# A change to a kernel

A Trainium2 kernel in Tile. Each change is traced through the code before it is run; then its result is given, and at the end why.

## The inputs

From the reference program:

~~~python
kernel_name = 'mk_adaln_ffn_d1_seqx_r4_c95fc1'
~~~

The reference program's inputs, by name, type and shape:

~~~text
x: float32 [32, 64, 1024]
itok_B_8_3872: int32 [32]
L0_cond_log_dt: float32 [64]
L0_cond_C: float32 [64, 64, 2]
L0_cond_log_A_real: float32 [64, 64]
L0_cond_A_imag: float32 [64, 64]
L0_cond_D: float32 [64]
L0_ffn_gate_qweight: int32 [128, 2752]
L0_ffn_gate_scales: float16 [8, 2752]
L0_ffn_gate_zeros: int32 [8, 344]
L0_ffn_up_qweight: int32 [128, 2752]
L0_ffn_up_scales: float16 [8, 2752]
L0_ffn_up_zeros: int32 [8, 344]
L0_ffn_down_qweight: int32 [344, 1024]
L0_ffn_down_scales: float16 [22, 1024]
L0_ffn_down_zeros: int32 [22, 128]
~~~

## The kernel

This version passes the check below. Parts that the changes do not touch are left out, as marked.

~~~python
from contextlib import ExitStack, nullcontext
import numpy as np
import concourse.bass as bass
import concourse.tile as tile
from concourse import mybir
from concourse._compat import with_exitstack
F32 = mybir.dt.float32
F16 = mybir.dt.float16
F8 = mybir.dt.float8e4
I32 = mybir.dt.int32
I8 = mybir.dt.int8
U8 = mybir.dt.uint8
AF = mybir.ActivationFunctionType
ALU = mybir.AluOpType
SIZE = {F32: 4, I32: 4, F16: 2}
PSUM = bass.MemoryType.PSUM
DRAM = bass.MemoryType.DRAM
B, H, L, N = 32, 64, 1024, 64
INTER = 2752
GH, GI = 8, 22
NT = 43
GU_CHUNKS = [(0, 512), (512, 512), (1024, 512), (1536, 512), (2048, 512), (2560, 192)]
KSCALE = 64.0
# ... lines 24 to 32 stand in the diff
LN2_LO = -2.12194440e-4
TWO_PI = 6.283185307179586
EXPM1 = (0.00139338, 0.00836325, 0.04166646, 0.16666577, 0.5, 1.0)
def split_bits(v, *bits):
    parts = []
    for b in bits:
        e = np.floor(np.log2(abs(v)))
        q = 2.0 ** (e - b + 1)
        p = np.floor(v / q) * q
        parts.append(float(p))
        v -= p
    return parts + [float(np.float32(v))]
C1, C2, C3 = split_bits(TWO_PI, 8, 8)
NCONST = 108
def shape_constants():
    c = np.zeros((128, NCONST), np.float32)
    c[:, 0:32] = np.arange(32)
    c[:, 32:64] = 32 * np.arange(32)
    c[:64, 64], c[64:, 64] = 0.0, -0.25
    c[:64, 65], c[64:, 65] = -0.25, 0.0
    c[:64, 66], c[64:, 66] = 2.0, -2.0
    c[:, 76] = 1.0
    c[:, 68:76] = np.arange(128)[:, None] + 128 * np.arange(8)[None, :]
    return c
def head_coefficients(nc, side, co, temp, prm, sgn, h0, nh):
    t = lambda n=1: temp([128, n, nh], F32) if n > 1 else temp([128, nh], F32)
    ts, tt, stt = nc.vector.tensor_scalar, nc.vector.tensor_tensor, nc.vector.scalar_tensor_tensor
    gt, gs = side.tensor_tensor, side.tensor_scalar
    hs = slice(h0, h0 + nh)
    wide = lambda a: a.unsqueeze(1).to_broadcast([128, 2, nh])
    def expm1_parts(x):
        n = x.shape[1] if len(x.shape) == 3 else 1
        k, r, q, p2 = t(n), t(n), t(n), t(n)
        ts(k, x, LOG2E, MAGIC, ALU.mult, ALU.add)
        ts(k, k, -MAGIC, None, ALU.add)
        stt(r, k, -LN2_HI, x, ALU.mult, ALU.add)
        stt(r, k, -LN2_LO, r, ALU.mult, ALU.add)
        ts(p2.bitcast(I32), k, 127.0, 8388608.0, ALU.add, ALU.mult)
        ts(q, r, EXPM1[0], None, ALU.mult)
        for c in EXPM1[1:]:
            stt(q, q, c, r, ALU.add, ALU.mult)
        return q, p2
    ex = t(2)
    ts(ex, prm[:, 0:2, hs], -87.0, 88.0, ALU.max, ALU.min)
    q, p2 = expm1_parts(ex)
    stt(ex, q, 1.0, p2, ALU.add, ALU.mult)
    ea, dt = ex[:, 0], ex[:, 1]
    aim, c2 = prm[:, 2, hs], prm[:, 3:5, hs]
    na, wh, wl = (co[k][:, hs] for k in ("na", "wh", "wl"))
    w, m = t(), t()
    stt(na, ea, -1.0, dt, ALU.mult, ALU.mult)
    tt(w, aim, dt, ALU.mult)
    yield
    ts(wh, w, 1.0 / TWO_PI, MAGIC / 8192.0, ALU.mult, ALU.add)
    ts(wh, wh, -MAGIC / 8192.0, None, ALU.add)
    stt(wl, wh, -C1, w, ALU.mult, ALU.add)
    stt(wl, wh, -C2, wl, ALU.mult, ALU.add)
    stt(wl, wh, -C3, wl, ALU.mult, ALU.add)
    ts(m, wh, MAGIC, -MAGIC, ALU.add, ALU.add)
    tt(wh, wh, m, ALU.subtract)
    ts(wl, wl, 1.0 / TWO_PI, None, ALU.mult)
    fr, sn, sh = t(), t(), t()
    tt(fr, wh, wl, ALU.add)
    ts(fr, fr, 0.5, -0.5, ALU.min, ALU.max)
    a2, m2, d, p, q2, wri, sd, wa, wb = t(), t(), t(), t(2), t(2), t(2), t(2), t(2), t(2)
    gt(a2, ea, ea, ALU.mult)
    gt(m2, aim, aim, ALU.mult)
    gt(d, a2, m2, ALU.add)
    gt(p, c2, wide(ea), ALU.mult)
    gt(q2, c2, wide(aim), ALU.mult)
    gt(wri[:, 0], q2[:, 1], p[:, 0], ALU.subtract)
    gt(wri[:, 1], q2[:, 0], p[:, 1], ALU.add)
    yield
    nc.scalar.activation(sh, fr, AF.Sin, scale=3.1415925)
    nc.scalar.activation(sn, fr, AF.Sin, scale=6.283185)
    nc.vector.reciprocal(d, d)
    gs(sd[:, 0], d, sgn, None, ALU.mult)
# ... lines 110 to 114 left out
    ts(x2, na, -87.0, None, ALU.max)
    q, p2 = expm1_parts(x2)
    em, e = t(), t()
    tt(em, q, p2, ALU.mult)
    stt(e, q, 1.0, p2, ALU.add, ALU.mult)
    stt(em, p2, -1.0, em, ALU.add, ALU.add)
    cm, n0, n1 = t(), t(), t()
    stt(cm, sh, -2.0, sh, ALU.mult, ALU.mult)
    stt(n0, cm, 1.0, em, ALU.add, ALU.mult)
    tt(n1, e, sn, ALU.mult)
    tt(n0, n0, cm, ALU.add)
    ab = co["ab"][:, :, hs]
    tt(wa, wa, wide(n0), ALU.mult)
    tt(wb, wb, wide(n1), ALU.mult)
    tt(ab[:, 0], wa[:, 0], wb[:, 0], ALU.add)
    tt(ab[:, 1], wa[:, 1], wb[:, 1], ALU.subtract)
    yield
def decay_tables(nc, pool, co, cst, h0):
    xd = pool.tile([128, 8, 64], F32, name=f"xd{h0 // 8}", bufs=1, tag=f"xd{h0 // 8 % 4}")
    for h in range(8):
        nc.scalar.activation(xd[:, h, :], cst[:, 0:64], AF.Exp, scale=co["na"][:, h0 + h:h0 + h + 1])
    return xd
def decay_tables_wide(nc, pool, co, cst, h0, nh):
    xd = pool.tile([128, nh, 64], F32, name=f"xw{nh}")
    for h in range(0, nh, 8):
        nc.gpsimd.tensor_tensor(
            xd[:, h:h + 8], co["na"][:, h0 + h:h0 + h + 8].unsqueeze(2).to_broadcast([128, 8, 64]),
            cst[:, 0:64].unsqueeze(1).to_broadcast([128, 8, 64]), ALU.mult)
    yield
    nc.scalar.activation(xd, xd, AF.Exp)
    yield [xd[:, h:h + 8] for h in range(0, nh, 8)]
def phase_tables(nc, side, pool, co, cst, h0, nh):
    ts, tt, stt = nc.vector.tensor_scalar, nc.vector.tensor_tensor, nc.vector.scalar_tensor_tensor
    hs = slice(h0, h0 + nh)
    idx = cst[:, 0:64].unsqueeze(1).to_broadcast([128, nh, 64])
    per = lambda a, n: a[:, hs].unsqueeze(2).to_broadcast([128, nh, n])
    t = lambda name, n: pool.tile([128, nh, n], F32, name=name)
    off1, off2 = cst[:, 64:65], cst[:, 65:66]
    ph, pl = t("ph", 64), t("pl", 64)
    tt(ph, per(co["wh"], 64), idx, ALU.mult)
    side.tensor_tensor(pl, per(co["wl"], 64), idx, ALU.mult)
    r1, r2 = t("r1", 64), t("r2", 32)
    ts(r1, ph, off1, MAGIC, ALU.add, ALU.add)
    ts(r2, ph[:, :, 32:], off2, MAGIC, ALU.add, ALU.add)
    stt(r1, r1, MAGIC, ph, ALU.subtract, ALU.subtract)
    stt(r2, r2, MAGIC, ph[:, :, 32:], ALU.subtract, ALU.subtract)
    stt(r1, r1, off1, pl, ALU.subtract, ALU.subtract)
    stt(r2, r2, off2, pl[:, :, 32:], ALU.subtract, ALU.subtract)
    for r in (r1, r2):
        nc.scalar.activation(r, r, AF.Sin, scale=3.1415925)
    for r in (r1, r2):
        sq_op = nc.scalar.activation(r, r, AF.Square, scale=1.4142135623730951)
    return r1, r2, sq_op
def kernel_factors(nc, pool, co, xd, s1, s2, h0, nh):
    tt, stt = nc.vector.tensor_tensor, nc.vector.scalar_tensor_tensor
    per = lambda a: a[:, h0:h0 + nh].unsqueeze(2).to_broadcast([128, nh, 32])
    t = lambda name: pool.tile([128, 8, 32], F32, name=name, bufs=2)[:, :nh, :]
    e1, e2 = t("e1t"), t("e2t")
    stt(e2, s1[:, :, :32], 1.0, xd[:, :, :32], ALU.subtract, ALU.mult)
    stt(e1, s1[:, :, 32:], 1.0, per(co["ab"][:, 0]), ALU.subtract, ALU.mult)
    stt(s2, s2, 1.0, per(co["ab"][:, 1]), ALU.subtract, ALU.mult)
    tt(e1, e1, s2, ALU.add)
    last = tt(e1, e1, xd[:, :, 32:], ALU.mult)
    return e1, e2, last
class ScratchPool:
    def __init__(self, take):
        self.take = take
    def tile(self, shape, dtype, name):
        return self.take(shape, dtype, name)
class Core:
    def __init__(self, ctx, tc, io):
        self.tc, self.nc, self.io = tc, tc.nc, io
        pool = lambda name, **k: ctx.enter_context(tc.tile_pool(name=name, **k))
        self.keep = pool("keep", bufs=1)
        self.cv = pool("cv", bufs=2)
        self.fw = pool("fw", bufs=2)
# ... lines 191 to 211 stand in the diff
    def dve(self, ns):
        self.lag = max(-LAG_LIMIT, min(LAG_LIMIT, self.lag + ns))
# ... lines 214 to 220 stand in the diff
                n *= d
            size = n * SIZE[dt] // 2
            for sp in spaces:
                if sp[1] + size <= sp[0].shape[1]:
                    v = sp[0][:shape[0], sp[1]:sp[1] + size].bitcast(dt)
                    sp[1] += size
                    if len(shape) == 3:
                        v = v.rearrange("p (a b) -> p a b", b=shape[2])
                    return v
            raise ValueError(name)
        return take
    def after(self, key):
        return self.tc.issue_after(self.marks[key]) if key in self.marks else nullcontext()
    def mark(self, key, inst):
        self.marks[key] = inst.ins
    def load_params(self, take):
        nc, io = self.nc, self.io
        self.prm = take([128, 5, H], F32)
        nc.sync.dma_start(self.prm, io["prm"])
        self.cst = self.keep.tile([128, NCONST], F32, name="cst")
        nc.sync.dma_start(self.cst, io["cst"])
    def load_small(self):
        nc, io, take = self.nc, self.io, self.take
        self.lens = take([128, B], I32)
        nc.sync.dma_start(self.lens, io["lens"])
        self.sgu = take([128, NT, GH], F16)
        nc.sync.dma_start(self.sgu, io["sgu"])
        self.sdn = take([128, GH, GI], F16)
        nc.sync.dma_start(self.sdn, io["sdn"])
    def masks(self):
        nc = self.nc
        lf = self.take([128, B], F32)
        nc.vector.tensor_copy(lf, self.lens)
        self.mask = self.keep.tile([128, 8, B], F32, name="mask")
        nc.vector.tensor_tensor(
            self.mask,
            self.cst[:, 68:76].unsqueeze(2).to_broadcast([128, 8, B]),
            lf.unsqueeze(1).to_broadcast([128, 8, B]),
            ALU.is_lt,
        )
        nc.vector.tensor_scalar(self.mask, self.mask, 1.0 / KSCALE, None, ALU.mult)
    def scale_ratios(self, s16, nt, g, name, last_factor):
        nc, keep = self.nc, self.keep
        ratio = keep.tile([128, nt, g - 1], F32, name=name + "r")
        last = keep.tile([128, nt], F32, name=name + "l")
        s, z = self.take([128, nt, g], F32), self.take([128, nt, g], F32)
        nc.scalar.copy(s, s16)
        for t0, t1, p0, p1, f in last_factor:
            nc.scalar.mul(last[p0:p1, t0:t1], s[p0:p1, t0:t1, g - 1], f)
        nc.vector.tensor_scalar(z, s, 0.0, 2.0 ** -60, ALU.is_equal, ALU.mult)
        nc.vector.tensor_tensor(s, s, z, ALU.add)
        for t0 in range(0, nt, 11):
            t1 = min(nt, t0 + 11)
            nc.vector.reciprocal(z[:, t0:t1], s[:, t0:t1])
        nc.vector.tensor_tensor(ratio, s[:, :, : g - 1], z[:, :, 1:], ALU.mult)
# ... lines 276 to 283 stand in the diff
                             skip_group_check=True)
        kb = pool.tile([32, 2, 8, 32], F16, name="kb", bufs=2)[:, :, :nh, :]
        nc.scalar.activation(kb[:, 0], q, AF.Copy, scale=KSCALE)
        nc.vector.scalar_tensor_tensor(kb[:, 1], q, KSCALE, kb[:, 0], ALU.mult, ALU.subtract)
        for k in range(2):
            nc.sync.dma_start(self.kpad[h0:h0 + nh, k, 128:].rearrange("h (a b) -> a h b", b=32), kb[:, k])
        self.known.update(range(h0, h0 + nh))
    def taps(self, pool, h0):
        if h0 // 16 not in self.dm:
            dm = pool.tile([1, 16, 32], F32, name="dm") if h0 != 16 else self.take([1, 16, 32], F32)
            self.nc.sync.dma_start(dm, self.io["dpad"][:, h0:h0 + 16, :])
# ... lines 295 to 341 stand in the diff
        u = self.cv.tile([128, 8, 4, B], F32, name="u", bufs=1)
        nc.sync.dma_start(u, src)
        uh = self.cv.tile([128, 8, 4, B], F16, name="uh")
        ul = self.cv.tile([128, 8, 4, B], F16, name="ul")
        nc.vector.tensor_copy(uh, u)
        self.dve(600)
# ... lines 348 to 355 stand in the diff
        self.nc.sync.dma_start(
            t0, bass.AP(self.kpad.tensor, self.kpad.offset + h * 2304 + 1, ap=[[1, 128], [1152, 2], [1, L]])
        )
        return t0
# ... lines 360 to 377 stand in the diff
                    q[:, d:, h % 2, :], t0[:, lw, 128 * d:128 * d + 128], uu[:, 0:8 - d, h % 4, :],
                    start=(d == 0 and k == 0 and h % 2 == 0), stop=(d == 7 and k == 2 and h % 2 == 1),
                    skip_group_check=True,
                )
# ... lines 382 to 395 stand in the diff
    def conv(self, blk):
        for h in range(16):
            yield from self.conv_head(16 * blk + h)
    def unpack(self, src, zsrc, dst, rows, w):
        nc, up = self.nc, self.up
        ts = nc.vector.tensor_scalar
        p = up.tile([128, 512], I32, name="upk_p")[:rows, :w]
        nc.sync.dma_start(p, src)
# ... lines 404 to 410 stand in the diff
        ts(a[:, 0], p, LOW_NIBBLES, None, ALU.bitwise_and)
        ts(a[:, 1], p, 4, LOW_NIBBLES, ALU.logical_shift_right, ALU.bitwise_and)
        self.dve(UNPACK_SPLIT_NS * w / 512)
        yield
        minus = z.bitcast(I8)
        for j in range(8):
            q = a[:, j % 2].bitcast(U8).rearrange("p (c e b) -> p e c b", e=2, b=4)[:, :, :, j // 2]
            out = m[:, j, :].rearrange("p (c e) -> p e c", e=2)
            nc.vector.tensor_tensor(out, q, minus, ALU.add, saturate=False)
            self.dve(UNPACK_NIBBLE_NS * w / 512)
            if j % 2 == 1 and j < 7:
                yield
        nc.sync.dma_start(dst.rearrange("(r j) w -> r j w", j=8), m)
    def unpack_gu(self, which, w0, w):
        md = self.dram.tile([L, w], F8, name=f"m{which}{w0}")
        yield from self.unpack(
            self.io["qgu"][which, :, w0:w0 + w], self.io["zgu"][which, :, w0 // 8:(w0 + w) // 8], md, 128, w)
        load = lambda d, a, b: self.nc.sync.dma_start(d, md[:, a:b].rearrange("(g p) w -> p g w", p=128))
        full = min(w, 2688 - w0)
        load(self.wgu[which][w0 // 512], 0, full)
        if full < w:
            load(self.wmix[:, :, 64 * which:64 * which + 64], full, w)
    def unpack_dn(self, i, w0, w):
        rows = (128, 128, 88)[i]
        md = self.dram.tile([rows * 8, w], F8, name=f"md{i}_{w0}")
        yield from self.unpack(
            self.io["qdn"][128 * i:128 * i + rows, w0:w0 + w],
            self.io["zdn"][128 * i:128 * i + rows, w0 // 8:(w0 + w) // 8], md, rows, w)
        ng = rows * 8 // 128
        wd = self.wd[i][w0 // 512]
        self.nc.sync.dma_start(wd[:, 0:ng], md[:ng * 128, :].rearrange("(g p) w -> p g w", p=128))
# ... lines 442 to 550 stand in the diff
    def drain(gens):
        for u, ahead in zip(gens, gens[2:] + [None, None]):
            for n, _ in enumerate(u):
                if n == 1 and ahead is not None:
# ... lines 555 to 563 stand in the diff
    c.load_params(take)
    zero = take([H, 2, 128], F16)
    nc.gpsimd.memset(zero, 0.0)
    warm = take([128, 1], F32)
    nc.vector.memset(warm, 0.0)
    nc.scalar.activation(warm, warm, AF.Exp)
    co = c.co = {k: keep.tile([128, H], F32, name=k) for k in ("wh", "wl", "na")}
    co["ab"] = keep.tile([128, 2, H], F32, name="ab")
    steps = head_coefficients(nc, nc.vector, co, take, c.prm, c.cst[:, 66:67], 0, 32)
# ... lines 573 to 583 stand in the diff
    tables = ScratchPool(take)
# ... lines 585 to 653 stand in the diff
    A = np.asarray
    xt = A(x).transpose(2, 1, 0)
    C = A(L0_cond_C)
    log_dt = np.broadcast_to(A(L0_cond_log_dt)[None, :], (N, H))
    prm = np.stack([A(L0_cond_log_A_real).T, log_dt, A(L0_cond_A_imag).T, C[:, :, 0].T, C[:, :, 1].T], 1)
    dpad = np.zeros((1, H, 32), np.float32)
    dpad[0, :, 0] = A(L0_cond_D)
    gs, us, ds = A(L0_ffn_gate_scales), A(L0_ffn_up_scales), A(L0_ffn_down_scales)
    cols = np.concatenate([gs[:, :2688], us[:, :2688], gs[:, 2688:], us[:, 2688:]], 1)
    zgu = np.stack([A(L0_ffn_gate_zeros), A(L0_ffn_up_zeros)], 0)
    io = {
        "xT": xt,
        "xF": xt.reshape(8, 128, H, B)[:, ::-1].reshape(L, H, B),
        "prm": np.concatenate([prm, prm], 0),
        "cst": shape_constants(),
        "dpad": dpad,
        "lens": np.broadcast_to(A(itok_B_8_3872)[None, :], (128, B)),
        "sgu": cols.reshape(GH, NT, 128).transpose(2, 1, 0),
        "sdn": ds.reshape(GI, 8, 128).transpose(2, 1, 0),
        "zgu": np.repeat(zgu, 16, 1),
        "zdn": np.repeat(A(L0_ffn_down_zeros), 16, 0),
        "qgu": np.stack([A(L0_ffn_gate_qweight), A(L0_ffn_up_qweight)], 0),
        "qdn": A(L0_ffn_down_qweight),
    }
    return {k: np.ascontiguousarray(v) for k, v in io.items()}
def kernel(**inputs):
    import concourse.bacc as bacc
    from concourse.bass_utils import run_bass_kernel_spmd
    arrays = layout(**inputs)
    nc = bacc.Bacc("TRN2", target_bir_lowering=False, num_devices=1)
    io = {k: nc.dram_tensor(k, v.shape, mybir.dt.from_np(v.dtype), kind="ExternalInput").ap()
          for k, v in arrays.items()}
    io["out"] = nc.dram_tensor("out", (L, H * B), F32, kind="ExternalOutput").ap()
    with tile.TileContext(nc) as tc:
        tile_ssm_ffn(tc, io)
    r = run_bass_kernel_spmd(nc, [arrays], core_ids=[0])
    out = r.results[0]["out"].reshape(L, H, B)
    return np.ascontiguousarray(out.transpose(2, 1, 0))
~~~

## The check

Each version is built for the chip and then run in the instruction-level simulator with its race detector on. The run must end, and the outputs must be finite and agree with the reference within bounds. A version can fail by a data race, a semaphore race, a deadlock, NaN or inf, wrong values, a read of memory that it has not written, or a refusal by the build. The simulator fills memory that was never written with NaN and refuses most reads of bytes that still belong to an earlier tile. Tile gives a tile its slot at its first write; tiles of one tag take their slots in the order in which the code first writes them, while other ready work may be reordered; a deadlock over slots is found when the kernel is built.

## Change 1, to the kernel above

~~~diff
--- before.py
+++ after.py
@@ -24,9 +24,8 @@
 MAGIC = 12582912.0
 LOW_NIBBLES = 0x0F0F0F0F
 UNPACK_SPLIT_NS, UNPACK_NIBBLE_NS = 900, 600
-UNPACK_RATE, CONV1_RATE = 0.25, 0.4
-GU_SIDE_RATES, DN_SIDE_RATE = {1: 0.2, 2: 0.15}, 1.0
-CHAIN_LEAD = 1.34
+UNPACK_RATE, LATE_RATE = 0.3, 1.8
+CHAIN_LEAD = 2.0
 LAG_LIMIT = 3000.0
 LOG2E = 1.4426950408889634
 LN2_HI = 0.693359375
@@ -191,21 +190,22 @@
         self.up_stack = ctx.enter_context(ExitStack())
         self.up = self.up_stack.enter_context(tc.tile_pool(name="up", bufs=2, side="right"))
         self.dram = pool("dram", bufs=1, space=DRAM)
-        self.ps_ch = pool("ps_ch", bufs=6, space=PSUM)
-        self.ps_cv = pool("ps_cv", bufs=2, space=PSUM)
+        self.ps = pool("ps", bufs=4, space=PSUM)
         self.lag = 0.0
         self.kpad = self.dram.tile([H, 2, 1152], F16, name="kpad")
         self.dm, self.known = {}, set()
         self.marks = {}
-        self.sg, self.t0, self.us = {}, {}, {}
+        self.sg, self.t0, self.us, self.raw = {}, {}, {}, {}
         keep = self.keep
         self.wgu = [[keep.tile([128, GH, min(w, 2688 - w0)], F8, name=f"w{which}{w0}") for w0, w in GU_CHUNKS]
                     for which in range(2)]
         self.wmix = keep.tile([128, GH, 128], F8, name="wmix")
         self.x = [[keep.tile([128, 8, 512], F16, name=f"x{k}{b}") for k in "hl"] for b in range(2)]
-        self.ih = keep.tile([128, 21, 512], F16, name="ih")
-        self.il = keep.tile([128, 21, 512], F16, name="il")
-        self.ic = keep.tile([128, 512], F16, name="ic")
+        self.ihl = keep.tile([128, 21, 2, 512], F16, name="ihl")
+        self.ic = [keep.tile([128, 512], F16, name=f"ic{b}") for b in range(2)]
+        self.spill = self.dram.tile([21, 128, 2, 512], F16, name="spill")
+    def psum(self, name):
+        return self.ps.tile([128, 2, 512], F32, name=name, tag="ch")
     def pool_first(self, out, a, b, op):
         with self.tc.high_priority(offset=300):
             self.nc.gpsimd.tensor_tensor(out, a, b, op)
@@ -214,7 +214,8 @@
     def act(self, ns):
         self.lag = max(-LAG_LIMIT, min(LAG_LIMIT, self.lag - ns))
     def scratch(self, tiles):
-        spaces = [[t.rearrange("p g t -> p (g t)"), 0] for t in tiles]
+        spaces = [[t.rearrange("p g t -> p (g t)") if len(t.shape) == 3 else t.rearrange("p g k t -> p (g k t)"), 0]
+                  for t in tiles]
         def take(shape, dt, name=None):
             n = 1
             for d in shape[1:]:
@@ -276,8 +277,7 @@
         return ratio, last
     def make_kernel(self, pool, e1, e2, h0, nh):
         nc = self.nc
-        bank = dict(pool=self.ps_ch, tag="ch") if h0 < 16 else dict(pool=self.ps_cv, tag="cv")
-        q = bank["pool"].tile([32, 8, 32], F32, name="kq", tag=bank["tag"])[:, :nh, :]
+        q = self.psum("kq")[:32, 0, :32 * nh].rearrange("p (h n) -> p h n", n=32)
         nc.tensor.matmul(q, self.cst[0:1, 76:108], self.dm[h0 // 16][:, h0 % 16:h0 % 16 + nh], start=True, stop=False, skip_group_check=True)
         for h in range(nh):
             nc.tensor.matmul(q[:, h, :], e1[:, h, :], e2[:, h, :], start=False, stop=(h == nh - 1),
@@ -295,47 +295,54 @@
             self.dm[h0 // 16] = dm
     def group(self, pool, h0, nh, xd, tables=None):
         nc, co = self.nc, self.co
-        side = nc.vector if h0 < 16 else nc.gpsimd
+        side = nc.vector if h0 < 32 else nc.gpsimd
         self.taps(pool, h0)
-        with self.after({16: ("y", 4), 24: ("y", 7)}.get(h0)):
-            s1, s2, sq_op = phase_tables(nc, side, tables or pool, co, self.cst, h0, nh)
-        self.mark(f"sq{h0}", sq_op)
-        self.dve(2000)
+        s1, s2, sq_op = phase_tables(nc, side, tables or pool, co, self.cst, h0, nh)
+        self.mark(("sq", h0), sq_op)
+        self.dve(3900)
+        self.act(3000)
         yield
         e1, e2, last = kernel_factors(nc, pool, co, xd[:, h0 % 8:h0 % 8 + nh], s1, s2, h0, nh)
         self.mark(("e", h0), last)
-        self.dve(1000)
+        self.dve(2100)
         self.factors = e1, e2
         yield
         self.make_kernel(pool, e1, e2, h0, nh)
         yield
-    def groups(self, pool, starts):
-        if len(starts) == 4:
-            steps = decay_tables_wide(self.nc, pool, self.co, self.cst, starts[0], 32)
-            next(steps)
-            for _ in range(4):
-                yield
-            with self.after("act"):
-                xds = next(steps)
-        else:
-            with self.after("sq8"):
-                xds = [decay_tables(self.nc, pool, self.co, self.cst, h0) for h0 in starts]
+    def groups(self, pool, tables, starts):
+        steps = decay_tables_wide(self.nc, tables, self.co, self.cst, starts[0], 8 * len(starts))
+        next(steps)
+        for _ in range(4):
+            yield
+        with self.after("act"):
+            xds = next(steps)
         self.act(2000 * len(xds))
         yield
         for h0, xd in zip(starts, xds):
             yield from self.group(pool, h0, 8, xd)
-    def conv_fetch(self, h0):
-        src = self.io["xF"][:, h0:h0 + 4, :].rearrange("(c p) h b -> p c h b", p=128)
-        cut = lambda d: self.take([128, 8, 4 * B], d).rearrange("p c (h b) -> p c h b", b=B)
-        u, uh, ul = cut(F32), cut(F16), cut(F16)
-        self.nc.sync.dma_start(u, src)
-        return u, uh, ul
-    def conv_split(self, u, uh, ul):
-        with self.after("sq4"):
+    def conv_fetch(self, k):
+        src = self.io["xF"][:, 4 * k:4 * k + 4, :].rearrange("(c p) h b -> p c h b", p=128)
+        if k < 4:
+            self.raw[k] = [self.take([128, 32 * B], d) for d in (F32, F16, F16)]
+            raw = self.raw[k]
+        else:
+            raw = [self.raw[k - 4][0]]
+        u = [r.rearrange("p (c h b) -> p c h b", h=4, b=B) for r in raw]
+        self.nc.sync.dma_start(u[0], src)
+        if k >= 4:
+            u += [self.cv.tile([128, 8, 4, B], F16, name=n) for n in ("uh", "ul")]
+        self.us[k] = u
+    def conv_split(self, k, after):
+        u, uh, ul = self.us[k]
+        with self.after(after and ("sq", after)):
             self.nc.scalar.copy(uh, u)
-        with self.after(("e", 4)):
-            self.nc.vector.tensor_tensor(ul, u, uh, ALU.subtract)
-        return uh, ul
+        self.act(1000)
+        with self.after(after and ("e", after)):
+            if k < 4:
+                self.nc.vector.tensor_tensor(ul, u, uh, ALU.subtract)
+            else:
+                self.pool_first(ul, u, uh, ALU.subtract)
+        self.us[k] = uh, ul
     def conv_load(self, h0):
         nc = self.nc
         src = self.io["xF"][:, h0:h0 + 4, :].rearrange("(c p) h b -> p c h b", p=128)
@@ -348,8 +355,8 @@
         self.pool_first(ul, u, uh, ALU.subtract)
         return uh, ul
     def toeplitz(self, h):
-        if h < 8 or 11 <= h < 16:
-            j = h if h < 8 else h - 9
+        j = h % 11
+        if h < 32 and j < 8:
             t0 = self.wgu[j % 2][1 + j // 2].rearrange("p g w -> p (g w)").bitcast(F16).rearrange("p (k l) -> p k l", k=2)
         else:
             t0 = self.cv.tile([128, 2, L], F16, name="t0", bufs=3)
@@ -360,18 +367,17 @@
     def conv_head(self, hh):
         nc = self.nc
         h = hh % 16
-        for k in (hh, hh + 1):
-            if k // 4 not in self.us and k // 16 == hh // 16:
+        for k in range(hh, hh + 4):
+            if hh >= 32 and k // 4 not in self.us and k // 16 == hh // 16:
                 self.us[k // 4] = self.conv_load(4 * (k // 4))
-        for k in range(hh, hh + (5 if hh < 16 else 3)):
-            if k not in self.t0 and k // 16 == hh // 16 and k in self.known:
+        for k in range(hh, hh + (9 if hh < 32 else 3)):
+            if k not in self.t0 and k // 32 == hh // 32 and k in self.known:
                 self.t0[k] = self.toeplitz(k)
         uh, ul = self.us[hh // 4]
         t0 = self.t0[hh]
-        if h % 2 == 0:
-            bank, tag = (self.ps_ch, "ch") if hh < 16 else (self.ps_cv, "cv")
-            self.cq = bank.tile([128, 8, 2, B], F32, name="cq", tag=tag)
-        q = self.cq
+        if h % 4 == 0:
+            self.cq = self.psum("cq").rearrange("p k (c h b) -> p k c h b", h=2, b=B)
+        q = self.cq[:, h % 4 // 2]
         for d in range(8):
             for k, (lw, uu) in enumerate(((0, uh), (0, ul), (1, uh))):
                 nc.tensor.matmul(
@@ -382,14 +388,13 @@
             yield
         if h % 2 == 1:
             ts = slice(32 * (h - 1), 32 * (h + 1))
-            y = self.ys.pop(0) if hh < 16 else self.cv.tile([128, 8, 2, B], F32, name="y", bufs=1)
+            y = self.cv.tile([128, 8, 2, B], F32, name="y", bufs=2)
             yv = y.rearrange("p g h b -> p g (h b)")
             xh, xl = self.x[hh // 16 % 2]
             with self.tc.high_priority(offset=100), nullcontext():
-                self.mark(("y", hh // 2), nc.vector.tensor_tensor(
-                    y, q, self.mask.unsqueeze(2).to_broadcast([128, 8, 2, B]), ALU.mult))
+                nc.vector.tensor_tensor(y, q, self.mask.unsqueeze(2).to_broadcast([128, 8, 2, B]), ALU.mult)
                 nc.scalar.copy(xh[:, :, ts], yv)
-                split = nc.vector if hh == 15 else nc.gpsimd
+                split = nc.vector if hh % 32 == 31 else nc.gpsimd
                 split.tensor_tensor(xl[:, :, ts], yv, xh[:, :, ts], ALU.subtract)
             self.dve(660)
             self.act(570)
@@ -404,7 +409,7 @@
         z = up.tile([128, 2, 64], I32, name="upk_z")[:rows, :, :w // 8]
         nc.sync.dma_start(z[:, 0], zsrc)
         yield
-        a = up.tile([128, 2, 512], I32, name="upk_a")[:rows, :, :w]
+        a = up.tile([128, 2, 512], I32, name="upk_a", bufs=1)[:rows, :, :w]
         m = up.tile([128, 8, 512], F8, name="upk_m")[:rows, :, :w]
         ts(z[:, 1], z[:, 0], 4, None, ALU.logical_shift_right)
         ts(z, z, LOW_NIBBLES, -1, ALU.bitwise_and, ALU.bitwise_xor)
@@ -442,109 +447,119 @@
         if i == 2:
             for half in range(2):
                 self.nc.sync.dma_start(wd[64 * half:64 * half + 64, 5], md[640:704, :])
-    def rescale(self, q, col):
+    def rescale(self, q, col, n=1):
         if self.lag <= 0:
-            self.dve(660)
+            self.dve(130 + 535 * n)
             self.nc.vector.tensor_scalar(q, q, col, None, ALU.mult)
         else:
-            self.act(580)
+            self.act(220 + 370 * n)
             self.mark("act", self.nc.scalar.activation(q, q, AF.Copy, scale=col))
-    def gu_chain(self, ct, blk):
+    def gu_chain(self, ct):
         nc = self.nc
-        q = self.ps_ch.tile([128, 512], F32, name="chq", tag="ch")
-        xh, xl = self.x[blk % 2]
+        q = self.psum("chq")
         cols = slice(128 * (ct % 21 % 4), 128 * (ct % 21 % 4) + 128)
         for g in range(GH):
             lw = self.wmix[:, g] if ct == 42 else self.wgu[ct // 21][ct % 21 // 4][:, g, cols]
-            nc.tensor.matmul(q, lw, xh[:, g, :], start=(g == 0), stop=False, skip_group_check=True)
-            nc.tensor.matmul(q, lw, xl[:, g, :], start=False, stop=(g == GH - 1), skip_group_check=True)
+            for b, (xh, xl) in enumerate(self.x):
+                nc.tensor.matmul(q[:, b], lw, xh[:, g, :], start=(g == 0), stop=False, skip_group_check=True)
+                nc.tensor.matmul(q[:, b], lw, xl[:, g, :], start=False, stop=(g == GH - 1), skip_group_check=True)
             if g < GH - 1:
-                self.rescale(q, self.rgu[:, ct, g:g + 1])
+                self.rescale(q, self.rgu[:, ct, g:g + 1], 2)
                 yield
         last = self.lgu[:, ct:ct + 1]
         if ct < 21:
-            sg = self.fw.tile([128, 512], F32, name="sg", tag="sg", bufs=3)
+            sg = self.fw.tile([128, 2, 512], F32, name="sg", tag="sg", bufs=2)
             nc.scalar.activation(sg, q, AF.Silu, scale=last)
-            self.act(580)
+            self.act(1000)
             self.sg[ct] = sg
         elif ct < 42:
             i = ct - 21
-            v = self.fw.tile([128, 512], F32, name="v", bufs=2)
+            v = self.fw.tile([128, 2, 512], F32, name="v", bufs=1)
+            spill = self.fw.tile([128, 2, 512], F16, name="spill", bufs=1)
             nc.vector.scalar_tensor_tensor(v, q, last, self.sg.pop(i), ALU.mult, ALU.mult)
-            nc.scalar.copy(self.ih[:, i, :], v)
-            self.dve(660)
-            self.act(520)
-            self.pool_first(self.il[:, i, :], v, self.ih[:, i, :], ALU.subtract)
+            self.dve(1200)
+            for b, hl in enumerate((self.ihl[:, i], spill)):
+                nc.scalar.copy(hl[:, 0], v[:, b])
+                self.act(520)
+                self.pool_first(hl[:, 1], v[:, b], hl[:, 0], ALU.subtract)
+            nc.sync.dma_start(self.spill[i], spill)
         else:
-            sg = self.fw.tile([128, 512], F32, name="sg", tag="sg", bufs=3)
-            v = self.fw.tile([128, 512], F32, name="v", bufs=2)
-            a, b = slice(0, 64), slice(64, 128)
-            nc.scalar.activation(sg[b], q[a], AF.Silu, scale=last[a])
-            nc.vector.scalar_tensor_tensor(v[b], q[b], last[b], sg[b], ALU.mult, ALU.mult)
-            nc.scalar.copy(self.ic[b], v[b])
-            nc.vector.tensor_tensor(self.ic[a], v[b], self.ic[b], ALU.subtract)
-        yield
-    def dn_chain(self, nt, blk):
+            sg = self.fw.tile([128, 2, 512], F32, name="sg", tag="sg", bufs=2)
+            v = self.fw.tile([128, 2, 512], F32, name="v", bufs=1)
+            lo, hi = slice(0, 64), slice(64, 128)
+            nc.scalar.activation(sg[hi], q[lo], AF.Silu, scale=last[lo])
+            nc.vector.scalar_tensor_tensor(v[hi], q[hi], last[hi], sg[hi], ALU.mult, ALU.mult)
+            for b, ic in enumerate(self.ic):
+                nc.scalar.copy(ic[hi], v[hi, b])
+                nc.vector.tensor_tensor(ic[lo], v[hi, b], ic[hi], ALU.subtract)
+        yield
+    def dn_chain(self, n0, blk):
         nc = self.nc
-        q = self.ps_ch.tile([128, 512], F32, name="chq", tag="ch")
+        q = self.psum("chq")
         for g in range(GI):
-            lw = self.wd[g // 8][nt // 4][:, g % 8, 128 * (nt % 4):128 * (nt % 4) + 128]
+            for k in range(2):
+                nt = n0 + k
+                lw = self.wd[g // 8][nt // 4][:, g % 8, 128 * (nt % 4):128 * (nt % 4) + 128]
+                if g < 21:
+                    nc.tensor.matmul(q[:, k], lw, self.ihl[:, g, 0], start=(g == 0), stop=False, skip_group_check=True)
+                    nc.tensor.matmul(q[:, k], lw, self.ihl[:, g, 1], start=False, stop=False, skip_group_check=True)
+                    self.rescale(q[:, k], self.rdn[:, nt, g:g + 1])
+                else:
+                    nc.tensor.matmul(q[:, k], lw, self.ic[blk % 2], start=False, stop=True, skip_group_check=True)
             if g < 21:
-                nc.tensor.matmul(q, lw, self.ih[:, g, :], start=(g == 0), stop=False, skip_group_check=True)
-                nc.tensor.matmul(q, lw, self.il[:, g, :], start=False, stop=False, skip_group_check=True)
-                self.rescale(q, self.rdn[:, nt, g:g + 1])
+                if n0 == 6 and blk % 2 == 0:
+                    nc.sync.dma_start(self.ihl[:, g], self.spill[g])
                 yield
-            else:
-                nc.tensor.matmul(q, lw, self.ic, start=False, stop=True, skip_group_check=True)
-        rows, cols = slice(128 * nt, 128 * nt + 128), slice(512 * blk, 512 * blk + 512)
-        xr = self.res[nt] if blk == 3 else self.residual(self.fw, nt, blk)
-        o = self.fw.tile([128, 512], F16, name="o", bufs=2)
-        self.act(580)
-        for part in ((slice(0, 256), slice(256, 512)) if (blk, nt) == (3, 7) else (slice(0, 512),)):
-            nc.scalar.activation(o[:, part], q[:, part], AF.Copy, scale=self.ldn[:, nt:nt + 1])
-            (nc.gpsimd if blk < 3 else nc.vector).tensor_tensor(xr[:, part], xr[:, part], o[:, part], ALU.add)
-        nc.sync.dma_start(self.io["out"][rows, cols], xr)
-        yield
-    def residual(self, pool, nt, blk):
-        rows, cols = slice(128 * nt, 128 * nt + 128), slice(512 * blk, 512 * blk + 512)
-        xr = pool([128, 512], F32) if callable(pool) else pool.tile([128, 512], F32, name="xr", tag="sg", bufs=3)
-        self.nc.sync.dma_start(xr, self.io["xT"].rearrange("l h b -> l (h b)")[rows, cols])
+        rows, cols = slice(128 * n0, 128 * n0 + 256), slice(512 * blk, 512 * blk + 512)
+        xr = self.res[n0 // 2] if blk == 3 else self.residual(self.fw, n0, blk)
+        o = self.fw.tile([128, 2, 512], F16, name="o", bufs=1)
+        for k in range(2):
+            self.act(580)
+            nc.scalar.activation(o[:, k], q[:, k], AF.Copy, scale=self.ldn[:, n0 + k:n0 + k + 1])
+            (nc.gpsimd if blk < 3 else nc.vector).tensor_tensor(xr[:, k], xr[:, k], o[:, k], ALU.add)
+        nc.sync.dma_start(self.io["out"][rows, cols].rearrange("(k p) t -> p k t", p=128), xr)
+        yield
+    def residual(self, pool, n0, blk):
+        rows, cols = slice(128 * n0, 128 * n0 + 256), slice(512 * blk, 512 * blk + 512)
+        xr = pool([128, 2, 512], F32) if callable(pool) else pool.tile([128, 2, 512], F32, name="xr", tag="sg", bufs=2)
+        self.nc.sync.dma_start(
+            xr, self.io["xT"].rearrange("l h b -> l (h b)")[rows, cols].rearrange("(k p) t -> p k t", p=128))
         return xr
 def roll(items, width, sides, lead):
     items, active, clock = list(items), [], 0
-    credit = {}
+    stage, credit = -1, {}
     def begin():
+        nonlocal stage
         item = items.pop(0)
-        for key in sides:
-            if item[0] == "gu" and item[1] == key[1] + 1:
-                for side, _ in sides[key]:
-                    for _ in side:
-                        pass
+        if item[0] != stage:
+            for side, _ in sides.get(stage, ()):
+                for _ in side if stage in (0, 2) else ():
+                    pass
+            stage = item[0]
         active.append(item)
         return item
     def room():
-        return items and len(active) < width(items[0])
+        return items and len(active) < width(items[0][0])
     while items or active:
         while room() and clock >= lead * len(active):
             begin()
         for c in list(active):
-            kind, blk, gen = c
             try:
-                next(gen)
+                next(c[1])
             except StopIteration:
                 active.remove(c)
                 if room():
-                    next(begin()[2])
-            if kind == "dn" and any(a[0] == "gu" and a[1] == blk for a in active):
+                    next(begin()[1])
+            if any(a[0] < stage for a in active):
                 continue
-            for side, rate in sides.get((kind, blk), ()):
+            for side, rate in sides.get(stage, ()):
                 credit[side] = credit.get(side, 0.0) + rate
                 while credit[side] >= 1:
                     credit[side] -= 1
                     next(side, None)
         clock += 1
 @with_exitstack
-def tile_ssm_ffn(ctx, tc, io, blocks=4):
+def tile_ssm_ffn(ctx, tc, io):
     nc = tc.nc
     c = Core(ctx, tc, io)
     keep = c.keep
@@ -555,9 +570,9 @@
                     next(ahead)
                 yield
     unpacks = ([c.unpack_gu(which, w0, w) for w0, w in GU_CHUNKS for which in range(2)]
-               + [c.unpack_dn(i, w0, 512) for i in range(3) for w0 in (0, 512)])
+               + [c.unpack_dn(i, w0, 512) for w0 in (0, 512) for i in range(3)])
     unpack_it = drain(unpacks)
-    c.take = c.scratch([c.ih, c.il])
+    c.take = c.scratch([c.ihl])
     kg_stack = ExitStack()
     kg = kg_stack.enter_context(tc.tile_pool(name="kg", bufs=1))
     take = c.scratch(c.x[1])
@@ -573,11 +588,14 @@
     next(steps)
     c.taps(kg, 0)
     c.load_small()
-    loads = [c.conv_fetch(4 * k) for k in range(2)]
+    for k in range(2):
+        c.conv_fetch(k)
     nc.sync.dma_start(c.kpad[:, :, 0:128], zero)
     next(unpacks[0])
     next(unpacks[1])
-    loads += [c.conv_fetch(4 * k) for k in range(2, 4)]
+    for k in range(2, 4):
+        c.conv_fetch(k)
+    c.taps(kg, 16)
     xd = [decay_tables(nc, kg, co, c.cst, h0) for h0 in (0, 8)]
     next(steps)
     next(steps)
@@ -585,69 +603,85 @@
     def busy(n):
         e1, e2 = (e.rearrange("p h n -> p (h n)") for e in c.factors)
         for _ in range(n):
-            wq = c.ps_ch.tile([128, 128], F32, name="wq", tag="ch")
-            nc.tensor.matmul(wq, e1, e2, start=True, stop=True)
-    for k, (h0, nh) in enumerate(((0, 4), (4, 4), (8, 8))):
-        for _ in c.group(kg, h0, nh, xd[h0 // 8], tables if nh == 4 else None):
+            nc.tensor.matmul(c.psum("wq")[:, 0, :128], e1, e2, start=True, stop=True)
+    g8 = c.group(kg, 8, 8, xd[1])
+    for k, h0 in enumerate((0, 4)):
+        for _ in c.group(kg, h0, 4, xd[0], tables):
             pass
-        for h in range(h0, min(h0 + nh, 11)):
+        for h in range(h0, h0 + 4):
             c.t0[h] = c.toeplitz(h)
-        if k < 2:
-            busy(8 - 4 * k)
-            c.us[k] = c.conv_split(*loads[k])
-    c.taps(kg, 16)
+        busy(8 - 4 * k)
+        c.conv_split(k, h0)
+    next(g8)
+    next(g8)
     c.masks()
-    c.us[2] = c.conv_split(*loads[2])
-    c.us[3] = c.conv_split(*loads[3])
+    with c.after(("sq", 8)):
+        xd += [decay_tables(nc, kg, co, c.cst, h0) for h0 in (16, 24)]
     tc.no_sync_barrier()
-    take = c.scratch(c.x[1])
-    ys = [take([128, 8, 2 * B], F32).rearrange("p c (h b) -> p c h b", b=B) for _ in range(8)]
-    c.ys = ys
-    second = c.groups(kg, (16, 24))
+    g16, g24 = (c.group(kg, h0, 8, xd[h0 // 8]) for h0 in (16, 24))
     def ratios_gu():
         c.rgu, c.lgu = c.scale_ratios(c.sgu, NT, GH, "gu", [
             (0, 21, 0, 128, 1.0), (21, 42, 0, 128, 0.0625), (42, 43, 0, 64, 1.0), (42, 43, 64, 128, 0.0625)])
     def ratios_dn():
         c.rdn, c.ldn = c.scale_ratios(c.sdn, GH, GI, "dn", [(0, 8, 0, 128, 16.0)])
-    events = {"U": lambda: next(unpack_it, None), "R": ratios_gu, "D": ratios_dn}
-    for i, _ in enumerate(c.conv(0)):
-        for e in ("" if i % 8 else "UR" if i == 56 else "UD" if i == 120 else "U"):
-            events[e]()
-    def middle():
-        yield from second
-        kg_stack.close()
-        wdp = ctx.enter_context(tc.tile_pool(name="wdp", bufs=1))
-        c.wd = [[wdp.tile([128, (8, 8, 6)[i], 512], F8, name=f"wd{i}{half}") for half in range(2)] for i in range(3)]
-        yield from c.conv(1)
-    def late_groups():
+    def both(f, *ks):
+        def run():
+            for k in ks:
+                f(k)
+        return run
+    unpack = lambda: next(unpack_it, None)
+    events = {
+        7: [lambda: next(g16)],
+        15: [lambda: next(g8), both(lambda k: c.conv_split(k, 8), 2, 3), lambda: next(g16), lambda: next(g24)],
+        31: [lambda: next(g24)],
+        47: [lambda: next(g16), both(c.conv_fetch, 4, 5)],
+        71: [both(lambda k: c.conv_split(k, None), 4)],
+        79: [lambda: next(g24)],
+        87: [both(c.conv_fetch, 6, 7)],
+        103: [both(lambda k: c.conv_split(k, None), 5)],
+        128: [ratios_gu],
+        159: [both(lambda k: c.conv_split(k, None), 6)],
+        191: [both(lambda k: c.conv_split(k, None), 7)],
+        200: [ratios_dn],
+    }
+    def first_convs():
+        for blk in range(2):
+            yield from c.conv(blk)
+    for i, _ in enumerate(first_convs()):
+        for e in events.get(i, ()):
+            e()
+        if i > 31 and i % 8 == 0:
+            unpack()
+    kg_stack.close()
+    wdp = ctx.enter_context(tc.tile_pool(name="wdp", bufs=1))
+    c.wd = [[wdp.tile([128, (8, 8, 6)[i], 512], F8, name=f"wd{i}{half}") for half in range(2)] for i in range(3)]
+    def late():
         c.up_stack.close()
         with tc.tile_pool(name="kg2", bufs=1, side="right") as kg2:
             take = c.scratch(c.x[0])
             c.prm = take([128, 5, H], F32)
             nc.sync.dma_start(c.prm, io["prm"])
             yield from head_coefficients(nc, nc.gpsimd, co, take, c.prm, c.cst[:, 66:67], 32, 32)
-            yield from c.groups(kg2, (32, 40, 48, 56))
-        if blocks > 2:
-            yield from c.conv(2)
+            yield from c.groups(kg2, ScratchPool(take), (32, 40, 48, 56))
+        for blk in (2, 3):
+            yield from c.conv(blk)
+    def residuals():
+        take = c.scratch(c.x[0])
+        c.res = [c.residual(take, n0, 3) for n0 in (0, 2, 4, 6)]
+        yield
     order = []
     for i in range(21):
         order += [i, 21 + i]
     order.append(42)
     items = []
-    sides = {("gu", 0): [(unpack_it, UNPACK_RATE), (middle(), CONV1_RATE)], ("dn", 0): [(unpack_it, UNPACK_RATE)]}
-    def last_conv():
-        yield from c.conv(3)
-        take = c.scratch(c.x[0])
-        c.res = [c.residual(take, nt, 3) for nt in range(8)]
-    later = {1: late_groups(), 2: last_conv()}
-    for blk, side in later.items():
-        if blk + 1 < blocks:
-            sides[("gu", blk)], sides[("dn", blk)] = [(side, GU_SIDE_RATES[blk])], [(side, DN_SIDE_RATE)]
-    for blk in range(blocks):
-        items += [("gu", blk, c.gu_chain(ct, blk)) for ct in order]
-        items += [("dn", blk, c.dn_chain(nt, blk)) for nt in range(8)]
-    c.lag = -LAG_LIMIT
-    roll(items, lambda item: 4 if item[:2] == ("dn", blocks - 1) else 6, sides, CHAIN_LEAD)
+    late_it = late()
+    sides = {0: [(unpack_it, UNPACK_RATE)], 1: [(late_it, LATE_RATE)], 2: [(late_it, LATE_RATE)], 4: [(residuals(), 1.0)]}
+    for s in (0, 3):
+        items += [(s, c.gu_chain(ct)) for ct in order]
+        for k in (1, 2):
+            items += [(s + k, c.dn_chain(n0, 2 * (s // 3) + k - 1)) for n0 in (0, 2, 4, 6)]
+    c.lag = 0.0
+    roll(items, lambda stage: {0: 4, 1: 3, 2: 3, 3: 4, 4: 4, 5: 4}[stage], sides, CHAIN_LEAD)
 def layout(x, itok_B_8_3872, L0_cond_log_dt, L0_cond_C, L0_cond_log_A_real, L0_cond_A_imag, L0_cond_D,
            L0_ffn_gate_qweight, L0_ffn_gate_scales, L0_ffn_gate_zeros, L0_ffn_up_qweight, L0_ffn_up_scales,
            L0_ffn_up_zeros, L0_ffn_down_qweight, L0_ffn_down_scales, L0_ffn_down_zeros):
~~~

### Trace

1. Hunks in order.
 - Constants: new side rates, `CHAIN_LEAD`.
 - `Core.__init__`: one PSUM pool `ps`, 4 slots of `[128, 2, 512]` F32; `ihl` replaces `ih`/`il`; two `ic`; DRAM `spill`.
 - `scratch`: 4-D tiles.
 - `make_kernel`: `kq` in the first half of a `ps` tile.
 - `group`/`groups`: marks become tuples, `tables` becomes an argument.
 - `conv_fetch`/`conv_split`: index `k`, reused F32 buffers for `k >= 4`.
 - `toeplitz`: `j = h % 11`, aliases into `wgu` for `h < 32`.
 - `conv_head`: lookahead 9, one `cq` per four heads, `y` from `cv`.
 - `unpack`: `upk_a` with one buffer.
 - `gu_chain`/`dn_chain`/`residual`: two 512-column halves at once, spill and reload.
 - `roll` and the main function: stages 0 to 5, an events table over 32 heads, `unpack()` every 8 trips after 31.

2. PSUM size: one `ps` tile is 2 x 2 KiB = 2 banks, and 4 slots make the 8 banks. Each matmul of the chains and the convolution writes `q[:, b]`, `q[:, k]` or `self.cq[:, h % 4 // 2]`, 512 columns at most, so one bank. This agrees with the Trainium skill's PSUM page on one bank per matmul output. The `start=True` of each half clears only its own bank.

3. Can the 4 slots deadlock? Stage widths are 4, 3, 3, 4, 4, 4. Side work in stages 1 and 2 holds one `cq` or `kq` beside three chains. At the change from stage 2 to 3, `begin` drains `late_it` with at most three `dn` chains open, because the width of 4 gives room only at 3. Each `cq` is evacuated before the next is written. The count closes.

4. SBUF, bytes per partition. `keep`: `wgu` 43008, `wmix` 1024, `x` 32768, `ihl` 43008, `ic` 2048, small tiles about 4864, in all about 126720. `cv`: `u` 4096, `uh`/`ul` 8192, `t0` 12288, `y` 4096 = 28672. `fw`: `sg` 8192, `v` 4096, `spill` 2048, `o` 2048 = 16384. `up`: 4096 + 1024 + 4096 + 8192 = 17408. `kg`: `xd` 8192, phase tables 7168, factors 4096, `kb` 2048, `dm` 2048 = 23552. The sum is 212736 against about 212,800. It fits narrowly. `wdp` later takes 22528 in place of `kg`.

5. Scratch in `ihl`, in F16 elements of 21504: small loads 584, four `conv_fetch` 16384, `dm` 1024, `lf` 64, ratios 1376 + 704. The total is 20136, which fits. In `late`, `xw32` needs 4096 elements, exactly the second tile of `x[0]`, which the coefficient temporaries need not enter.

6. Input splits: each head has 8 yields, since `yield` stands inside `for d in range(8)`. Splits 2 and 3 come at trip 15, head 8 starts at 64. Splits 4, 5, 6, 7 come at 71, 103, 159, 191; their heads start at 128, 160, 192, 224. Raw buffers 0 to 3 are read by their first splits before fetches 4 to 7 refill them. The splits close.

7. The aliases: `t0 = self.wgu[j % 2][1 + j // 2]` for `j < 8`. So j = 0 is `wgu[0][1]`, used by heads 0, 11, 22; j = 1 is `wgu[1][1]`, heads 1, 12, 23; j = 2 is `wgu[0][2]`, heads 2, 13, 24. These are the tiles in which the gate and up weights finally live. When does the unpack write them?

8. Yields of `unpack`: one after the `z` load, one after the split, and three in the loop at j = 1, 3, 5. The first is consumed earlier, by `next(unpacks[0])`, `next(unpacks[1])` or `next(ahead)`. Thus `drain` yields four times per unpack, and the fifth call finishes it and starts the next. Unpack number n finishes on call 4(n + 1) + 1.

9. Calls: `if i > 31 and i % 8 == 0: unpack()`, so call c falls at trip 32 + 8(c - 1). Unpack 0 (`wgu[0][0]`) ends on call 5, trip 64. Unpack 1 (`wgu[1][0]`) ends on call 9, trip 96. Unpack 2 is `which` 0, `w0` 512: it ends on call 13, trip 128, with `load(self.wgu[which][w0 // 512], 0, full)`, a write over all of `wgu[0][1]`. Unpack 3 writes `wgu[1][1]` on call 17, trip 160. Unpack 4 writes `wgu[0][2]` on call 21, trip 192. Unpack 5 writes `wgu[1][2]` on call 25, trip 224.

10. When is the Toeplitz table of head 22 loaded? `g16` runs its third step at trip 47, so heads 16 to 23 are in `known`. The lookahead is `range(hh, hh + 9)`, and 22 first enters it at hh = 14, which starts at trip 112. Its matmuls are those of trips 176 to 183. The emitted order is therefore: table into `wgu[0][1]` near 112, weights into `wgu[0][1]` at 128, matmuls that take `t0[:, lw, ...]` at 176.

11. Could something reload the table? `if k not in self.t0` prevents it: `t0[22]` is already present. Could Tile keep the earlier bytes for the matmuls? The view is of the same single `keep` tile, not a new tile, so the recorded order is write, write, read. The synchronised read gets the later bytes, the fp8 weights.

12. Head 23: table into `wgu[1][1]` at trip 120, weights at 160, matmuls at 184 to 191. It is overwritten too. Head 24: table at trip 128, weights after the d = 0 matmuls at 192, so d = 1 to 7 read weights. Head 25 reads at 200 to 207, before its overwrite at 224, and is clean. The old code used `wgu[0][1]` only for head 0 and had no such overlap.

13. What does the wrong read give? The bytes are written in the same tile, so no unwritten or foreign tile is read. A nibble minus a zero lies in about -15 to 15; in this fp8 format the largest magnitude byte is 0x57, and 0x5757 as F16 has exponent field 21, a finite number near 118. No F16 NaN or inf pattern arises. `y` for heads 22 to 24 is finite but unrelated to the convolution. A later F16 overflow in `ihl` cannot be wholly excluded, as input scales are not printed.

14. Remaining places: the `spill` reload sits in the last `dn` chain of the block after its matmuls on `g`, and earlier chains are ahead in `g`. `residuals()` runs on the first stage-4 step with no stage-3 chain left, and four `[128, 2, 512]` F32 tiles fill `x[0]` exactly. These close.

15. Weighing: build, slots and space close on the printed lines. The overwrite of the tables of heads 22, 23 and 24 lies in the emitted order, so it occurs on every schedule and is ordered, hence not a race. The forecast is finite outputs that disagree with the reference, with overflow as a lesser possibility.

Verdict before the run: it gives wrong values (chance of passing: 5 in 100).

### Result

The version produced NaN or inf.

~~~text
NonfiniteError: o_5088 has 2509 nonfinite elements, 3.82843017578125%
~~~

## Trying a fix

Steps 9 to 12 found it: heads 22 to 24 multiply by weight bytes, and step 15's lesser possibility, overflow, here of F16, likely gives the 2509 nonfinite elements. Their 3.828 percent, of one 128 x 512 slice of `o`, lies below those heads' 3/16 share of their block. Weight loads into aliased tiles must follow the last first-half matmul.

~~~diff
--- before.py
+++ after.py
@@ -197,4 +197,5 @@
         self.marks = {}
         self.sg, self.t0, self.us, self.raw = {}, {}, {}, {}
+        self.held = []
         keep = self.keep
         self.wgu = [[keep.tile([128, GH, min(w, 2688 - w0)], F8, name=f"w{which}{w0}") for w0, w in GU_CHUNKS]
@@ -433,5 +434,9 @@
         load = lambda d, a, b: self.nc.sync.dma_start(d, md[:, a:b].rearrange("(g p) w -> p g w", p=128))
         full = min(w, 2688 - w0)
-        load(self.wgu[which][w0 // 512], 0, full)
+        fill = lambda: load(self.wgu[which][w0 // 512], 0, full)
+        if w0 > 0 and self.held is not None:
+            self.held.append(fill)
+        else:
+            fill()
         if full < w:
             load(self.wmix[:, :, 64 * which:64 * which + 64], full, w)
@@ -653,4 +658,7 @@
         if i > 31 and i % 8 == 0:
             unpack()
+    for fill in c.held:
+        fill()
+    c.held = None
     kg_stack.close()
     wdp = ctx.enter_context(tc.tile_pool(name="wdp", bufs=1))
~~~

Unpacks 2 to 5 still finish inside the loop, but their four loads into `wgu` are now emitted after all 256 trips, so the Toeplitz tables of heads 22 to 24 survive until their matmuls. The loads still precede every `gu_chain`, and unpack 6 ends only on call 29, after the loop's 28 calls. No SBUF is added, and each DRAM tile has its own name. A second fault hidden by the nonfinite values remains the main risk. Chance of passing: 84 in 100.

The patched version passed the check.

The run confirms that holding back the four loads cures the fault: those tables keep their bytes until their matmuls. It does not prove the overflow route, and the patched version was not run on a chip. Given up is the earlier emission of these four loads, at trips 128 to 224. A load has to follow only the last table matmul of its own tile, not the last first-half matmul; `wgu[1][2]`, last read at trip 207, needed no hold. Heads 26 to 29 need no further mending: loads into their tiles finish after the loop.

## Why change 1 failed

A table parked in a weight tile must have its last matmul emitted before the tile's weight load; Tile keeps the emitted order of a write and a read of the same bytes, right or wrong. The rule comes from the code. Before the change, 16 calls in a 128-trip loop protected these tiles: `wgu[0][1]` held only head 0's table when its load came, and unpacks 3 and later ended after the loop. A chip would be harmed too, since the wrong write is ordered before the read.

The trace in hindsight. The cause was found in steps 7 to 12; the choice of outcome failed in steps 13 and 15. Step 13 says "A later F16 overflow in `ihl` cannot be wholly excluded", and step 15 ranks it as "a lesser possibility" without an estimate. Table entries of up to about 155 in magnitude (0xD8D8 read as F16), summed over many products, make `y` large, and `v` is gate times up, so it grows about as the square. The F16 tile `o`, into which `nc.scalar.activation(o[:, k], q[:, k], AF.Copy, ...)` casts the down result, was printed, and it is the tile that the message names; a down result too large for F16 likely became inf there. Input scales are not printed, so this was a likelihood to weigh, not a proof.

Step 13's range is also off: `-1, ALU.bitwise_and, ALU.bitwise_xor` gives minus the zero minus one, so values run from -16 to 14 and the top magnitude byte is 0x58. The conclusion that the bytes are finite as F16 stands.

To carry over. When tables are parked in tiles that later hold other data, list for each tile the trip of its last read and of the overwriting load. When wrong bytes feed a product stored in F16, weigh overflow to inf before forecasting merely wrong values.
